# A change to a kernel

A Trainium2 kernel in raw Bass. Each change is traced through the code before it is run; then its result is given, and at the end why.

## The inputs

From the reference program:

~~~python
kernel_name = 'mk_vit_tower_cls_d1_tok_img1024_r4_c0a0ec'
~~~

The reference program's inputs, by name, type and shape:

~~~text
x: float32 [128, 3, 64, 64]
cls_tok: float32 [1, 1, 256]
L0_tok_W: float32 [256, 768]
L0_tok_b: float32 [256]
L0_tok_pos_emb: float32 [16, 256]
L0_attn_wq: float32 [256, 256]
L0_attn_wk_a: float32 [64, 256]
L0_attn_wk_b: float32 [256, 64]
L0_attn_wv_a: float32 [64, 256]
L0_attn_wv_b: float32 [256, 64]
L0_attn_wo: float32 [256, 256]
L0_ffn_Wq: float32 [256, 1024]
L0_ffn_bq: float32 [1024]
L0_ffn_Wk: float32 [256, 1024]
L0_ffn_bk: float32 [1024]
L0_ffn_Wv: float32 [256, 1024]
L0_ffn_bv: float32 [1024]
L0_ffn_Wr: float32 [256, 16]
L0_ffn_br: float32 [16]
L0_ffn_Wo: float32 [256, 256]
L0_ffn_bo: float32 [256]
~~~

## The kernel

This version passes the check below. Parts that the changes do not touch are left out, as marked.

~~~python
from contextlib import ExitStack
import concourse.bass as bass
from concourse import mybir
ALU = mybir.AluOpType
ACT = mybir.ActivationFunctionType
AX_X = mybir.AxisListType.X
F32 = mybir.dt.float32
F16 = mybir.dt.float16
I32 = mybir.dt.int32
P = 128
B = 128
D = 256
KT = D // P
NPATCH = 16
NTOK = NPATCH + 1
# ... lines 16 to 18 left out
NE, HD2 = 16, 64
# ... lines 20 to 22 left out
QROW = 32
IPG = P // QROW
NGRP = B // IPG
CHUNKS = [[0]] + [[4 * c + 1 + i for i in range(4)] for c in range(NPATCH // 4)]
UG = 2
UI = UG * IPG
NU = NGRP // UG
HH = NH1 // 2
ROWH = HH * NTOK
TP = IPG
NTILE = (B * NSLOT + NE * (TP - 1)) // TP
GR = 7
GU = 2 * GR
PU = GU * TP
NV = NTILE // GU
NPAIR = NTILE * TP
assert NV * GU == NTILE
TCOL = TP * NTOK
SLOTS = 3 * GR
WHEAD = 2 * KT * 192
PITCH = QROW * HD2
XS, WS = 16.0, 64.0
CONSTS = {}
# ... lines 46 to 48 left out
                  ("before", P), ("one", P), ("tri", NE * NE), ("tile_starts", B // TP), ("pair", NPAIR),
# ... lines 50 to 54 left out
NCONST = _at
def free(ap, *dims):
    return bass.AP(ap.tensor, ap.offset, [tuple(ap.ap[0])] + [tuple(d) for d in dims])
def flat(ap):
    return ap.rearrange("p a b -> p (a b)")
def build(nc, a, out, pair_rows):
    with ExitStack() as ctx:
        padded_rows = nc.dram_tensor("padded_rows", (NPAIR * QROW, HD2), F32, kind="Internal").ap()
        wsplit = nc.dram_tensor("wsplit", (NE, P, WHEAD), F16, kind="Internal").ap()
        def sb(name, cols, dt=F32):
            return ctx.enter_context(nc.sbuf_tensor(name, [P, cols], dt))
        def sem(name):
            return ctx.enter_context(nc.semaphore(name))
        r1 = sb("r1", 2 * 2 * UI * ROWH + NGRP * D)
        xT = r1[:, 0:4 * PKT * 512].rearrange("p (c k n) -> p c k n", c=4, k=PKT)
        kx = r1[:, 0:4 * UI * ROWH].rearrange("p (u f n) -> p u f n", u=2, f=2)
        v1 = r1[:, 4 * UI * ROWH:].rearrange("p (g d) -> p g d", g=NGRP)
        _half = NTOK * D // 2
# ... lines 73 to 79 stand in the diff
        wst = r1[:, 0:4 * 1536].rearrange("p (s n) -> p s n", s=4)
        r2 = sb("r2", 6144)
# ... lines 82 to 88 stand in the diff
        r3 = sb("r3", 2 * 2 * B * NTOK + B * QROW)
        qr = r3[:, 0:2 * B * NTOK].rearrange("p (f n) -> p f n", f=2)
        oT = qr
        kr = r3[:, 4352:8704].rearrange("p (f n) -> p f n", f=2)
        lat = r3[:, 8704:8704 + B * QROW]
        p1 = lat[:, 0:2048].rearrange("p (u b q) -> p u b q", u=2, b=32)
        p1T = lat[:, 2048:4096].rearrange("p (u b q) -> p u b q", u=2, b=32)
# ... lines 96 to 104 stand in the diff
        ring = sb("ring", SLOTS * WHEAD, F16)[:, :].rearrange("p (s n) -> p s n", s=SLOTS)
        wring = ring.rearrange("p s (k x d) -> p s k x d", k=KT, x=2)
        braw = sb("braw", 192)
        pick_row = sb("pick_row", NE)
        quad = sb("quad", IPG)
        head_part = sb("head_part", NE)
        wb = sb("wb", 192, F16)
        tile_head = sb("tile_head", NTILE, F16)
        ident16 = sb("ident16", P, F16)
        head16 = sb("head16", 1, F16)
        pairs_of = sb("pairs_of", NPAIR, F16)
        cst = sb("cst", NCONST)
        wq_all = sb("wq", KT * 2 * D)[:, :]
        wq = wq_all.rearrange("p (k t d) -> p k t d", k=KT, t=2)
        wo2x = wq_all[:, 0:KT * D].bitcast(F16).rearrange("p (x k d) -> p x k d", x=2, k=KT)
        wlat = sb("wlat", KT * P)[:, :].rearrange("p (k d) -> p k d", k=KT)
        wk = sb("wk", 2 * D)[:, :].rearrange("p (t d) -> p t d", t=2)
        wv = sb("wv", D)
        wo1 = sb("wo1", KT * D)[:, :].rearrange("p (k d) -> p k d", k=KT)
        wo2 = sb("wo2", KT * D)[:, :].rearrange("p (k d) -> p k d", k=KT)
        wr = sb("wr", KT * NE)[:, :].rearrange("p (k e) -> p k e", k=KT)
        tokb = sb("tokb", D)
        bo = sb("bo", D)
# ... lines 128 to 138 left out
        rt = r2[:, 2048:3584]
# ... lines 140 to 143 left out
        def bank(i, lo=0, hi=BANK):
            return ps[:, i * BANK + lo:i * BANK + hi]
        def const(name):
            lo, hi = CONSTS[name]
# ... lines 148 to 156 stand in the diff
        b_high = sem("b_high")
        b_split = sem("b_split")
        gap_clear = sem("gap_clear")
        picked = sem("picked")
        bd_ready = sem("bd_ready")
# ... lines 162 to 222 left out
        hbo_ready = sem("hbo_ready")
        xg_clear = sem("xg_clear")
        fill_done = sem("fill_done")
        fill_act = sem("fill_act")
# ... lines 227 to 233 stand in the diff
        mx2_ready = sem("mx2_ready")
        sub2_done = sem("sub2_done")
        exp2_done = sem("exp2_done")
# ... lines 237 to 239 left out
        pv2_done = sem("pv2_done")
# ... lines 241 to 254 left out
            return sum(-(-len(x) // 2) for x in CHUNKS[:c + 1])
        NPROJ = 4 * len(CHUNKS)
# ... lines 257 to 266 stand in the diff
            return i % 2 if k else i
        def turned_heads(k, i, x):
            lo, n = P * BATCHES[i][0], P * len(BATCHES[i])
            return ogT1[:, i % 2, x, 0:n] if k else ogT0[:, x, lo:lo + n]
        BATCHES = [list(range(n, min(n + 4, NTOK))) for n in range(0, NTOK, 4)]
        WO_BANKS = 6
        OG_FIRST = 4
        NFILL = 9
# ... lines 275 to 278 left out
        def _(sp):
            def load(name, dst, src):
                sp.dma_start(dst, src).then_inc(ld[name], 16)
# ... lines 282 to 286 left out
            load("tokb", tokb[:, :], a["tokb"].partition_broadcast(P))
            load("pos0", h[:, 1:5, :], a["pos"][0:4].partition_broadcast(P))
            patches(1)
            load("cst", cst[:, 0:CST_FIRST], a["cst"][:, 0:CST_FIRST])
            load("wq", wq, a["wq"])
            patches(2)
            patches(3)
            load("wlat", wlat, a["wlat"])
            load("wk", wk, a["wk"])
            load("x1", xT[:, 1], a["x"][1])
            load("pos1", h[:, 5:, :], a["pos"][4:].partition_broadcast(P))
# ... lines 298 to 308 stand in the diff
                    lo = at + NE // 2 * half
                    load("b", braw[lo:lo + NE // 2, :], a["w"][4 + half, 0].rearrange("(e d) -> e d", d=192))
            for s in range(4):
                sp.wait_ge(embedded, 4 if s < 2 else 8)
                load(f"w{s}", wst[:, s, :], a["w"][s])
# ... lines 314 to 317 left out
            def heads_of(v):
                _, head = nc.values_load_multi_w_load_instructions(
                    heads[0:1, GU * v:GU * v + GU], engines=(mybir.EngineType.SP,), min_val=0, max_val=NE - 1,
                    skip_runtime_bounds_check_because="the head of a tile, and no more than NE - 1")
                return head
            def weights_in(head, at):
                if at >= 3:
                    sp.wait_ge(v2_in, at - 2)
                for i in range(GR):
# ... lines 327 to 333 stand in the diff
            for v in range(NV):
                head = heads_of(v)
                weights_in(head, 2 * v)
                if v >= 3:
                    sp.wait_ge(o2_ready, 2 * (v - 2))
                    for j in range(IPG):
                        store_pairs(v - 3, j)
                weights_in(head, 2 * v + 1)
            for v in range(NV - 3, NV):
                sp.wait_ge(o2_ready, 2 * (v + 1))
                for j in range(IPG if v < NV - 1 else IPG // 2):
                    store_pairs(v, j)
            STORES = ((0, 4), (4, 8), (8, 12), (12, 15), (15, 17))
            for lo, hi in STORES:
                sp.wait_ge(y_ready, hi)
                sp.dma_start(out[:, lo:hi, :], h[:, lo:hi, :]).then_inc(stored, 16)
            sp.wait_ge(stored, 16 * len(STORES))
        @block.gpsimd
        def _(pool):
            pool.memset(lat, 0.0).then_inc(lat_clear, 1)
            pool.memset(braw[:, :], 0.0).then_inc(b_clear, 1)
            pool.wait_ge(ld["tokb"], 16)
            pool.wait_ge(ld["pos0"], 16)
            def bias(n):
                pool.tensor_tensor(h[:, n, :], h[:, n, :], tokb[:, :], ALU.add).then_inc(hb_ready, 1)
            def rotate(w, i):
                pool.tensor_tensor(w[:, 0, :], w[:, 0, :], const("cos"), ALU.mult).then_inc(turning, 1)
                pool.tensor_tensor(w[:, 1, :], w[:, 1, :], const("sin"), ALU.mult).then_inc(turning, 1)
# ... lines 362 to 365 left out
            pool.wait_ge(ld["cst"], 16)
            pool.wait_ge(ld["wq"], 16)
            for k in range(KT):
                rotate(wq[:, k], k)
            pool.wait_ge(ld["wk"], 16)
            rotate(wk, KT)
            pool.wait_ge(ld["pos1"], 16)
# ... lines 373 to 375 left out
            def expand(u):
                if u >= 2:
                    pool.wait_ge(s_done, u - 1)
                pool.tensor_tensor(
                    free(kx[:, u % 2, 0, :], (ROWH, UI), (NTOK, HH), (1, NTOK)),
                    free(kr[:, 0, UI * NTOK * u:], (NTOK, UI), (0, HH), (1, NTOK)),
                    free(const("own_head"), (0, UI), (1, HH), (0, NTOK)), ALU.mult).then_inc(kx0_ready, 1)
            def normalise(u):
                pool.wait_ge(rinv_ready, u + 1)
                pool.tensor_tensor(p1[:, u % 2, :, 0:NTOK], p1[:, u % 2, :, 0:NTOK],
                                   free(rinv[:, u % 2, :], (1, 32), (0, NTOK)), ALU.mult).then_inc(norm_done, 1)
# ... lines 387 to 396 left out
            def low_half(n):
                pool.wait_ge(xh_ready, n + 1)
                pool.tensor_tensor(xl[:, n, :], xs[:, n % 2, :], xh[:, n, :], ALU.subtract).then_inc(xl_ready, 1)
# ... lines 400 to 402 left out
            for u in range(2):
                pool.memset(free(xg[:, u, 0, NTOK:], (QROW, 2 * KT * PU), (1, 1)), 0.0).then_inc(xg_clear, 1)
                pool.memset(free(xg32[:, u, NTOK // 2 + 1:], (QROW // 2, 2 * KT * PU), (1, QROW // 2 - NTOK // 2 - 1)),
# ... lines 406 to 427 stand in the diff
            for s in range(NSLOT):
                pool.indirect_dma_start(og[:, s, :], None, padded_rows,
# ... lines 430 to 432 left out
        def _(act):
            def turned(c, k):
# ... lines 435 to 440 left out
                nc.scalar.activation(free(xnT[:, c % 2, 0, 2 * P * k:], (512, KT), (1, n)),
                                     free(bank(2 + k), (256, KT), (1, n)), ACT.Copy).then_inc(xnT_ready, 1)
            def project_out(r):
                act.wait_ge(proj_in, r + 1)
                chunk = CHUNKS[r // 4]
                nc.scalar.activation(free((qr if r % 4 < 2 else kr)[:, r % 2, chunk[0]:], (1, len(chunk)), (NTOK, B)),
                                     free(bank(4 + r % 4), (P, len(chunk)), (1, P)), ACT.Copy).then_inc(proj_act, 1)
            act.wait_ge(ld["cst"], 16)
# ... lines 449 to 452 left out
            def latents_out(c):
                chunk = CHUNKS[c]
                act.wait_ge(lat_in, c + 1)
                for g in range(UG):
                    nc.scalar.activation(
                        free(lat[:, chunk[0] + P * g:], (1, len(chunk)), (QROW * UI, NU), (QROW, IPG)),
                        free(bank(2, g), (P, len(chunk)), (UI, NU), (UG, IPG)), ACT.Copy).then_inc(lat_ready, 1)
            def split_high(s):
                act.wait_ge(ld[f"w{s}"], 16)
# ... lines 462 to 511 left out
            def odd_heads(u):
# ... lines 513 to 515 left out
                nc.scalar.activation(free(odd_part[:, 0, :], (136, 2), (NTOK, UI), (1, NTOK)),
                                     free(bank(4 + 2 * (u % 2), NTOK), (2 * NTOK, 2), (P, UI), (1, NTOK)),
                                     ACT.Copy, scale=const("odd")).then_inc(odd_ready, 1)
            for i in range(NU + 3):
                if i < NU:
                    act.wait_ge(sub_done, i + 1)
                    nc.scalar.activation(p1[:, i % 2, :, 0:NTOK], p1[:, i % 2, :, 0:NTOK], ACT.Exp,
                                         scale=HD1 ** -0.5).then_inc(exp_done, 1)
# ... lines 524 to 530 left out
            nc.scalar.activation(ident16[:, :], ident, ACT.Copy).then_inc(small, 1)
            for i in range(NTOK + 2):
                if i >= 2:
# ... lines 534 to 537 left out
                    nc.scalar.activation(xs[:, n % 2, :], h[:, n, :], ACT.Identity, bias=shift[:, n:n + 1],
                                         scale=rstd[:, NTOK + n:NTOK + n + 1]).then_inc(xs_ready, 1)
                if i < NTOK:
                    at = NTOK + i
                    act.wait_ge(mv2_ready, i + 1)
                    nc.scalar.activation(sd[:, at:at + 1], mv[:, at, 1:2], ACT.Sqrt, bias=const("eps_scaled"),
                                         scale=XS ** -2).then_inc(sd2_ready, 1)
                if i >= 2:
                    act.wait_ge(xs_ready, n + 1)
                    nc.scalar.activation(xh[:, n, :], xs[:, n % 2, :], ACT.Copy).then_inc(xh_ready, 1)
# ... lines 548 to 552 left out
            def fill_out(v, f):
                at = NFILL * v + f
                act.wait_ge(fill_done, at + 1)
                if v >= 2 and f == 0:
                    act.wait_ge(v2_in, 2 * (v - 1))
                    act.wait_ge(qk_done, 2 * (v - 1))
                if f < 8:
                    dst = free(xg[:, v % 2, f // 2, 8 * (f % 2):], (QROW, PU), (1, 8))
                    src = free(bank(fill_bank(at)), (1, PU), (PU, 8))
                else:
                    dst = free(xg[:, v % 2, 0, NPATCH:], (PU * QROW, 4), (QROW, PU))
                    src = free(bank(fill_bank(at)), (PU, 4), (1, PU))
                nc.scalar.activation(dst, src, ACT.Copy).then_inc(fill_act, 1)
            def q_out(v, r):
                act.wait_ge(qk_done, 2 * v + r + 1)
                if v < 2:
# ... lines 569 to 582 stand in the diff
                if v >= 2:
                    act.wait_ge(p2T_ready, v - 1)
                    act.wait_ge(rs2_ready, v - 1)
                for j in range(IPG):
                    rows = slice(QROW * j, QROW * j + QROW)
                    nc.scalar.activation(free(p2[rows, v % 2, 0, :], (GR * QROW, 2), (QROW, GR), (1, NTOK)),
                                         free(bank(5, NTOK * j)[rows], (BANK, 2), (TCOL, GR), (1, NTOK)),
                                         ACT.Copy).then_inc(picked, 1)
            def exponent(v):
                act.wait_ge(sub2_done, v + 1)
                nc.scalar.activation(p2[:, v % 2, :, 0:NTOK], p2[:, v % 2, :, 0:NTOK], ACT.Exp,
# ... lines 594 to 600 stand in the diff
                        fill_out(v + 1, f)
# ... lines 602 to 620 stand in the diff
            for j in range(IPG // 2, IPG):
                act.dma_start(pair_rows_of(NV - 1, j), o2[QROW * j:QROW * j + QROW, (NV - 1) % 2])\
                    .then_inc(o2_stored[(NV - 1) % 2], 16)
            for k in range(KT):
                s = 2 * k + 1
                act.wait_ge(og_ready[s], 16)
                for lo, hi in ((0, OG_FIRST), (OG_FIRST, NTOK)):
                    nc.scalar.activation(free(og2[:, lo, HD2 * s:], (D, hi - lo), (1, HD2)),
                                         free(og[:, s, HD2 * lo:], (HD2, hi - lo), (1, HD2)), ACT.Copy)\
# ... lines 630 to 639 left out
        def _(dve):
# ... lines 641 to 650 left out
            def norm_out(n):
# ... lines 652 to 657 left out
                dve.tensor_scalar(xn[:, n % 8, :], h[:, n, :], mv[:, n, 0:1], rstd[:, n:n + 1],
                                  ALU.subtract, ALU.mult).then_inc(xn_ready, 1)
# ... lines 660 to 837 left out
            dve.scalar_tensor_tensor(out=tile_head[:, :], in0=const("pair")[:, 0:NTILE], scalar=span[:, 1:2],
                                     in1=sq2[:, 0:NTILE], op0=ALU.is_lt, op1=ALU.mult).then_inc(head_col, 1)
# ... lines 840 to 848 left out
            dve.tensor_scalar(idx[:, :], at_slot, float(QROW), None, ALU.mult).then_inc(idx_ready, 1)
# ... lines 850 to 866 left out
            def fill_out(v, f):
                at = NFILL * v + f
                dve.wait_ge(fill_done, at + 1)
                if v >= 2 and f == 1:
                    dve.wait_ge(v2_in, 2 * (v - 1))
# ... lines 872 to 884 stand in the diff
                dve.wait_ge(mx2_ready, v + 1)
                dve.tensor_tensor(p2[:, v % 2, :, 0:NTOK], p2[:, v % 2, :, 0:NTOK],
                                  free(mx[:, v % 2, :], (1, GU), (0, NTOK)), ALU.subtract).then_inc(sub2_done, 1)
# ... lines 888 to 894 stand in the diff
                dve.wait_ge(rs2_ready, v + 1)
                if v >= 2:
                    dve.wait_ge(o2_ready, 2 * (v - 1))
                dve.reciprocal(rinv[:, v % 2, 0:GU], rs[:, v % 2, 0:GU]).then_inc(rinv2_ready, 1)
            def head_out(v, r):
                dve.wait_ge(pv2_done, 2 * v + r + 1)
                dve.wait_ge(rinv2_ready, v + 1)
                if v >= 2:
                    dve.wait_ge(o2_stored[v % 2], v // 2 * IPG * 16)
                dve.tensor_tensor(o2[:, v % 2, GR * r:GR * r + GR, :], free(bank(7), (HD2, GR), (1, HD2)),
                                  free(rinv[:, v % 2, GR * r:], (1, GR), (0, HD2)), ALU.mult).then_inc(o2_ready, 1)
            for f in FILL_DVE:
                fill_out(0, f)
            for v in range(NV):
                def next_fill(f):
                    if v + 1 < NV:
# ... lines 911 to 925 stand in the diff
                    head_out(v - 1, 1)
            soft_in(NV - 1)
            soft_out(NV - 1)
            head_out(NV - 1, 0)
            head_out(NV - 1, 1)
            dve.wait_ge(wo2_high, 1)
            dve.scalar_tensor_tensor(out=free(wo2x[:, 1, 0, :], (1, KT * D)), in0=free(wo2[:, 0, :], (1, KT * D)),
                                     scalar=WS, in1=free(wo2x[:, 0, 0, :], (1, KT * D)), op0=ALU.mult,
                                     op1=ALU.subtract).then_inc(wo2_split, 1)
            def lay_out(s):
                dve.wait_ge(og_ready[s], 16)
                for lo, hi in ((0, OG_FIRST), (OG_FIRST, NTOK)):
                    dve.tensor_copy(free(og2[:, lo, HD2 * s:], (D, hi - lo), (1, HD2)),
                                    free(og[:, s, HD2 * lo:], (HD2, hi - lo), (1, HD2))).then_inc(og2_dve, 1)
# ... lines 940 to 952 left out
            for i, batch in enumerate(BATCHES):
                if i + 1 < len(BATCHES):
                    low_heads(1, i + 1)
                for n in batch:
                    dve.wait_ge(wo2_done, n + 1)
                    dve.wait_ge(hbo_ready, n + 1)
                    dve.scalar_tensor_tensor(out=h[:, n, :], in0=bank(2 + n % WO_BANKS, 0, D), scalar=1 / (XS * WS),
                                             in1=h[:, n, :], op0=ALU.mult, op1=ALU.add).then_inc(y_ready, 1)
        @block.tensor
        def _(pe):
            def embed(n):
                c, i = divmod(n - 1, 4)
                pe.wait_ge(ld[f"x{c}" if c else f"x0_{i}"], 16)
                if n > 2:
                    pe.wait_ge(h_ready, n - 2)
                for k in range(PKT):
                    mm = pe.matmul(bank((n - 1) % 2, 0, D), xT[:, c, k, i * P:(i + 1) * P], tokw[:, k, :],
                                   start=k == 0, stop=k == PKT - 1)
                mm.then_inc(embedded, 1)
            def turn(c, k):
# ... lines 973 to 977 left out
                for i, n in enumerate(CHUNKS[c][2 * k:2 * k + 2]):
                    for t in range(KT):
                        mm = pe.transpose(bank(2 + k, 256 * t + P * i, 256 * t + P * i + P),
                                          xn[:, n % 8, P * t:P * t + P], ident)
                mm.then_inc(xn_turned, 1)
            def project(r, moving, weights, kts):
# ... lines 984 to 986 left out
                for k in range(kts):
                    mm = pe.matmul(bank(4 + r % 4, 0, n), weights(k)[:, P * (r % 2):P * (r % 2) + P], moving(k),
                                   start=k == 0, stop=k == kts - 1)
                mm.then_inc(proj_in, 1)
            def q_and_latents(c):
# ... lines 992 to 1000 left out
                for k in range(KT):
                    mm = pe.matmul(bank(2, 0, n), wlat[:, k, :], tokens(k), start=k == 0, stop=k == KT - 1)
# ... lines 1003 to 1011 left out
            pe.wait_ge(ld["tokw"], 16)
            for c in range(1, len(CHUNKS) + 1):
# ... lines 1014 to 1018 left out
                if c == 1:
                    pe.wait_ge(ld["cst"], 16)
# ... lines 1021 to 1028 left out
            def scores(u):
# ... lines 1030 to 1033 left out
                for f in range(2):
                    for i in range(UI):
                        j, at = QROW * (i % IPG), i // IPG * ROWH
                        img = UI * u + UG * (i % IPG) + i // IPG
                        mm = pe.matmul(bank(2 * (u % 2) + f, at, at + ROWH)[j:j + NTOK],
                                       qr[:, f, NTOK * img:NTOK * img + NTOK],
                                       kx[:, u % 2, f, ROWH * i:ROWH * i + ROWH], start=True, stop=True)
                mm.then_inc(s_done, 1)
            def weigh(u):
# ... lines 1043 to 1045 left out
                for turn, j in enumerate((0, 2, 1, 3)):
                    rows = slice(QROW * j, QROW * j + NTOK)
                    if turn >= 2:
                        pe.wait_ge(pv_done, IPG * u + turn - 1)
                    for g in range(UG):
                        for f in range(2):
                            at = 2 * P * (j % 2) + P * g + 2 * NTOK * f
                            for c in range(4):
                                b = 16 * f + HH * g + 2 * c
                                lo = P * f + QROW * c
                                mm = pe.matmul(bank(4 + 2 * (u % 2) + j // 2, at, at + 2 * NTOK)[QROW * c:QROW * c + QROW],
# ... lines 1057 to 1063 stand in the diff
                if r == 12:
                    scores(1)
                if r < 4:
# ... lines 1067 to 1069 left out
                for i in range(2):
                    g = 2 * r + i
                    mm = pe.matmul(bank(4 + r % 4, D * i, D * i + D), lat[:, P * g:P * g + P], wv[:, :],
                                   start=True, stop=True)
                mm.then_inc(v_in, 1)
            pe.wait_ge(v_act, NGRP // 4)
            pe.wait_ge(v_dve, NGRP // 4)
            for u in range(NU):
# ... lines 1078 to 1084 stand in the diff
                pe.wait_ge(xl_ready, n + 1)
                for k in range(KT):
                    for x in (xh, xl):
                        mm = pe.matmul(bank(4 + k, 0, P), x[:, n, P * k:P * k + P], ident16[:, :],
                                       start=n == 0 and x is xh, stop=n == NTOK - 1 and x is xl)
                return mm
            SUM_LAG = 5
            for n in range(NTOK + SUM_LAG):
                if n < NTOK:
                    if n >= 4:
                        pe.wait_ge(h2_ready, n - 3)
                    for k in range(KT):
                        mm = pe.matmul(bank(n % 4, 0, D), free(oT[:, k, n:], (NTOK, B)), wo1[:, k, :],
                                       start=k == 0, stop=k == KT - 1)
                    mm.then_inc(wo1_done, 1)
# ... lines 1100 to 1106 stand in the diff
            mm.then_inc(logits_done, 1)
            pe.wait_ge(mask_ready, 1)
# ... lines 1109 to 1115 left out
            def gather(v, f):
                at = NFILL * v + f
# ... lines 1118 to 1127 left out
                for i, (k, n) in enumerate(jobs):
                    x = (xh, xl)[k // KT]
                    lo = P * (k % KT)
                    mm = pe.matmul(bank(fill_bank(at), PU * i, PU * i + PU), x[:, n, lo:lo + P],
                                   pairs_of[:, PU * v:PU * v + PU], start=True, stop=True)
                mm.then_inc(fill_done, 1)
            def gathered(v):
                pe.wait_ge(fill_act, len(FILL_ACT) * (v + 1))
                pe.wait_ge(fill_dve, len(FILL_DVE) * (v + 1))
            TERMS = [(k, w, x) for k in range(KT) for w, x in ((0, 0), (1, 0), (0, 1))]
# ... lines 1138 to 1148 stand in the diff
                        mm = pe.matmul(dst, wring[:, slot_of(t), k, w, 0:P],
                                       free(xg[:, v % 2, KT * x + k, P * (t % GU):], (QROW, TP), (1, NTOK)),
                                       start=False, stop=m == len(TERMS) - 1)
                mm.then_inc(qk_done, 1)
            def v_of(v, r):
                at = 2 * v + r
# ... lines 1155 to 1161 stand in the diff
                    dst = bank(4, HD2 * i, HD2 * i + HD2)
                    pe.matmul(dst, free(tile_head[:, t:t + 1], (0, P)), wb[:, P:], start=True, stop=False)
                    for m, (k, w, x) in enumerate(TERMS):
                        mm = pe.matmul(dst, xg[:, v % 2, KT * x + k, P * g:P * g + P],
# ... lines 1166 to 1189 stand in the diff
            for f in range(NFILL):
                gather(0, f)
            for v in range(NV):
                def next_fills(*fs):
                    for f in fs:
                        if v + 1 < NV:
# ... lines 1196 to 1208 left out
                    weigh2(v - 1, 0)
                scores2(v, 1)
                if v >= 1:
# ... lines 1212 to 1218 stand in the diff
                pe.wait_ge(og2_act, 2 * (k + 1) - (i == 0))
                if k == 1:
                    pe.wait_ge(ogT_ready, i + 1 if i < 2 else e - 1)
                for at, n in enumerate(BATCHES[i]):
                    mm = pe.transpose(bank(turn_bank(k, i), P * at, P * at + P), og2[:, n, P * k:P * k + P], ident)
                mm.then_inc(og_turned, 1)
# ... lines 1225 to 1228 left out
            for i, batch in enumerate(BATCHES):
# ... lines 1230 to 1232 left out
                for at, n in enumerate(batch):
# ... lines 1234 to 1236 left out
                    for m, (k, x, w) in enumerate(terms):
                        mm = pe.matmul(bank(2 + n % WO_BANKS, 0, D), turned_heads(k, i, x)[:, P * at:P * at + P],
                                       wo2x[:, w, k, :], start=m == 0, stop=m == len(terms) - 1)
                    mm.then_inc(wo2_done, 1)
def constants(np, br):
    part = np.arange(P)
    tab = np.zeros((P, NCONST), np.float32)
    def put(name, value):
        lo, hi = CONSTS[name]
# ... lines 1246 to 1266 left out
def kernel(**inputs):
# ... lines 1268 to 1274 left out
    rows = np.concatenate([np.arange(D), np.arange(D) ^ 1])
    image = i["x"].reshape(B, 3, 4, 16, 4, 16).transpose(2, 1, 3, 5, 4, 0).reshape(4, PKT, P, 512)
    wk = np.zeros((P, 2 * D), np.float32)
    wk[:64] = i["L0_attn_wk_b"][rows].T
    wv = np.zeros((P, D), np.float32)
# ... lines 1280 to 1288 left out
        "tokw": tiled(i["L0_tok_W"].T),
# ... lines 1290 to 1293 left out
        "wq": tiled(i["L0_attn_wq"][rows].T).reshape(P, KT, 2, D),
        "wlat": tiled(np.concatenate([i["L0_attn_wk_a"], i["L0_attn_wv_a"]]).T),
        "wk": wk.reshape(P, 2, D),
        "wv": wv,
        "wo1": tiled(i["L0_attn_wo"].T),
        "w": np.concatenate([w, wb]),
        "wr": tiled(i["L0_ffn_Wr"]),
        "wo2": tiled(i["L0_ffn_Wo"]),
# ... lines 1302 to 1311 left out
~~~

## The check

Each version is built for the chip and then run in the instruction-level simulator with its race detector on. The run must end, and the outputs must be finite and agree with the reference within bounds. A version can fail by a data race, a semaphore race, a deadlock, NaN or inf, wrong values, a read of memory that it has not written, or a refusal by the build. The simulator fills memory that was never written with NaN and refuses most reads of bytes that still belong to an earlier tile.

## Change 1, to the kernel above

~~~diff
--- before.py
+++ after.py
@@ -73,7 +73,7 @@
         xh = r1[:, 0:_half].bitcast(F16).rearrange("p (n d) -> p n d", n=NTOK)
         xl = r1[:, _half:2 * _half].bitcast(F16).rearrange("p (n d) -> p n d", n=NTOK)
         _bd = 2 * _half
-        bd = r1[:, _bd:_bd + 2 * GU * P].rearrange("p (u g n) -> p u g n", u=2, g=GU)
+        bd = r1[:, _bd:_bd + 2 * GU * P].bitcast(F16).rearrange("p (u x g n) -> p u x g n", u=2, x=2, g=GU)
         _og = _bd + 2 * GU * P
         og = r1[:, _og:_og + NSLOT * NTOK * HD2].rearrange("p (s n) -> p s n", s=NSLOT)
         og2 = r1[:, 0:NTOK * D].rearrange("p (n d) -> p n d", n=NTOK)
@@ -82,7 +82,7 @@
         tokw = r2[:, 0:PKT * D].rearrange("p (k d) -> p k d", k=PKT)
         xn = r2[:, 1536:1536 + 8 * D].rearrange("p (r d) -> p r d", r=8)
         xnT = r2[:, 3584:3584 + 2 * KT * 512].rearrange("p (u k n) -> p u k n", u=2, k=KT)
-        v2 = r2[:, 0:1792].rearrange("p (u g d) -> p u g d", u=2, g=GU)
+        v2 = r2[:, 0:1792].bitcast(F16).rearrange("p (u x g d) -> p u x g d", u=2, x=2, g=GU)
         o2 = r2[:, 1792:3584].rearrange("p (u g d) -> p u g d", u=2, g=GU)
         p2 = r2[:, 3584:4480].rearrange("p (u g q) -> p u g q", u=2, g=GU)
         p2T = r2[:, 4480:5376].rearrange("p (u g q) -> p u g q", u=2, g=GU)
@@ -96,9 +96,13 @@
         _xg = 2 * KT * PU * QROW
         xg = r3[:, 0:_xg].bitcast(F16).rearrange("p (u k n) -> p u k n", u=2, k=2 * KT)
         xg32 = r3[:, 0:_xg].rearrange("p (u n) -> p u n", u=2)
-        q2 = r3[0:HD2, _xg:_xg + 2 * GU * P].rearrange("p (u g n) -> p u g n", u=2, g=GU)
-        _k2 = _xg + 2 * GU * P
-        k2 = r3[0:HD2, _k2:_k2 + 2 * GU * TCOL].rearrange("p (u n) -> p u n", u=2)
+        q2 = r3[:, _xg:_xg + GU * P].bitcast(F16).rearrange("p (u g n) -> p u g n", u=2, g=GU)
+        _k2 = _xg + GU * P
+        k2 = r3[:, _k2:_k2 + GU * TCOL].bitcast(F16).rearrange("p (u n) -> p u n", u=2)
+        _k2l = _k2 + GU * TCOL
+        k2l = r3[0:HD2, _k2l:_k2l + GU * TCOL].bitcast(F16).rearrange("p (u n) -> p u n", u=2)
+        _pT = _k2l + GU * TCOL
+        p2Tx = r3[:, _pT:_pT + 2 * GU * QROW].bitcast(F16).rearrange("p (u x g q) -> p u x g q", u=2, x=2, g=GU)
         ogT0 = r3[:, 0:NTOK * P].bitcast(F16).rearrange("p (x n) -> p x n", x=2)
         ogT1 = r3[:, NTOK * P:NTOK * P + 2 * BANK].bitcast(F16).rearrange("p (u x n) -> p u x n", u=2, x=2)
         h = sb("h", NTOK * D)[:, :].rearrange("p (n d) -> p n d", n=NTOK)
@@ -148,9 +152,9 @@
             return cst[:, lo:hi]
         ident = const("ident")
         ld = {n: sem(f"ld_{n}") for n in
-              ("tokw", "x0_0", "x0_1", "x0_2", "x0_3", "x1", "x2", "x3", "cst", "cst_rest", "cls", "pos0", "pos1", "tokb", "wq", "wlat", "wk", "wv",
-               "wo1", "wo2", "wr", "bo", "w0", "w1", "w2", "w3", "b")}
-        head_in = [sem(f"head_in{s}") for s in range(SLOTS)]
+              ("tokw", "x0_0", "x0_1", "x0_2", "x0_3", "x1", "x2", "x3", "cst", "cst_rest", "cls", "pos0", "pos1", "tokb", "wq", "wlat", "wk",
+               "late", "w0", "w1", "w2", "w3", "b")}
+        head_in = [sem(f"head_in{s}") for s in range(6)]
         w_stored = sem("w_stored")
         b_clear = sem("b_clear")
         made = sem("made")
@@ -227,7 +231,13 @@
         fill_dve = sem("fill_dve")
         qk_done = sem("qk_done")
         q2_ready = sem("q2_ready")
+        q2_low = sem("q2_low")
         k2_ready = sem("k2_ready")
+        k2_low = sem("k2_low")
+        k2_twice = sem("k2_twice")
+        v2_low = sem("v2_low")
+        pT_high = sem("pT_high")
+        pT_low = sem("pT_low")
         v2_in = sem("v2_in")
         v2_ready = sem("v2_ready")
         s2_done = sem("s2_done")
@@ -257,10 +267,16 @@
         HALF_PROJ = NPROJ // 2
         def pair_rows_of(v, j):
             return bass.AP(padded_rows.tensor, (v * PU + j) * PITCH, [(HD2, QROW), (IPG * PITCH, GU), (1, HD2)])
+        LATE = 5 * 16
+        FIRST_PART = 3
         def slot_of(t):
             return t % SLOTS
-        def uses_of(t):
-            return t // SLOTS + 1
+        def part_of(t):
+            at, i = divmod(t, GR)
+            return at % 3 * 2 + (i >= FIRST_PART)
+        def landed(t):
+            at, i = divmod(t, GR)
+            return 16 * (at // 3 + 1) * (GR - FIRST_PART if i >= FIRST_PART else FIRST_PART)
         def fill_bank(at):
             return at % 4 if at < NFILL else at % 2
         def turn_bank(k, i):
@@ -298,11 +314,11 @@
             load("cst_rest", cst[:, CST_FIRST:], a["cst"][:, CST_FIRST:])
             for c in range(2, 4):
                 load(f"x{c}", xT[:, c], a["x"][c])
-            load("wv", wv[:, :], a["wv"])
-            load("wo1", wo1, a["wo1"])
-            load("wo2", wo2, a["wo2"])
-            load("wr", wr, a["wr"])
-            load("bo", bo[:, :], a["bo"].partition_broadcast(P))
+            load("late", wv[:, :], a["wv"])
+            load("late", wo1, a["wo1"])
+            load("late", wo2, a["wo2"])
+            load("late", wr, a["wr"])
+            load("late", bo[:, :], a["bo"].partition_broadcast(P))
             sp.wait_ge(b_clear, 1)
             for half in range(2):
                 for at in (0, QROW):
@@ -327,7 +343,7 @@
                     t = GR * at + i
                     sp.dma_start(ring[:, slot_of(t), :],
                                  wsplit[bass.ds(head[t % GU], 1)].rearrange("o p n -> p (o n)"))\
-                        .then_inc(head_in[slot_of(t)], 16)
+                        .then_inc(head_in[part_of(t)], 16)
             def store_pairs(v, j):
                 sp.dma_start(pair_rows_of(v, j), o2[QROW * j:QROW * j + QROW, v % 2])\
                     .then_inc(o2_stored[v % 2], 16)
@@ -406,22 +422,53 @@
                             0.0).then_inc(xg_clear, 1)
             gaps = (QROW, 2 * GU * IPG), (1, QROW - NTOK)
             pool.memset(free(q2[:, 0, 0, NTOK:], *gaps), 0.0).then_inc(gap_clear, 1)
-            pool.memset(free(bd[:, 0, 0, NTOK:], *gaps), 0.0).then_inc(gap_clear, 1)
+            for u in range(2):
+                pool.memset(free(bd[:, u, 0, 0, NTOK:], *gaps), 0.0).then_inc(gap_clear, 1)
             pool.memset(free(p2[:, 0, 0, NTOK:], (QROW, 2 * GU), (1, QROW - NTOK)), 0.0).then_inc(gap_clear, 1)
-            pool.wait_ge(ld["bo"], 16)
+            pool.wait_ge(ld["late"], LATE)
             pool.wait_ge(xs_ready, NTOK)
             for n in range(NTOK):
                 pool.tensor_tensor(h[:, n, :], h[:, n, :], bo[:, :], ALU.add).then_inc(hbo_ready, 1)
-            def block_diagonal(v):
+            def keys_twice(v, r):
+                pool.wait_ge(k2_ready, 2 * v + r + 1)
+                if v >= 2:
+                    pool.wait_ge(s2_done, 2 * (v - 1))
+                if r == 0 and v == 0:
+                    pool.wait_ge(hbo_ready, NTOK)
+                elif r == 1 and v >= 1:
+                    pool.wait_ge(bd_ready, 2 * v)
+                else:
+                    pool.wait_ge(k2_twice, 2 * v + r)
+                lo, n = GR * TCOL * r, GR * TCOL
+                pool.tensor_copy(k2[0:HD2, v % 2, lo:lo + n], k2[HD2:P, v % 2, lo:lo + n]).then_inc(k2_twice, 1)
+            def split_weights(v):
                 pool.wait_ge(p2T_ready, v + 1)
+                used = lambda x: free(p2Tx[:, v % 2, x], (QROW, GU), (1, NTOK))
+                full = free(p2T[:, v % 2], (QROW, GU), (1, NTOK))
                 if v >= 2:
+                    pool.wait_ge(bd_ready, 2 * (v - 1))
+                pool.wait_ge(k2_twice, min(2 * v + 3, 2 * NV))
+                pool.tensor_copy(used(0), full).then_inc(pT_high, 1)
+                pool.wait_ge(pT_high, v + 1)
+                pool.tensor_tensor(used(1), full, used(0), ALU.subtract).then_inc(pT_low, 1)
+            def block_diagonal(v, x):
+                if x:
+                    pool.wait_ge(pT_low, v + 1)
+                elif v >= 2:
                     pool.wait_ge(pv2_done, 2 * (v - 1))
-                pool.tensor_tensor(free(bd[:, v % 2, 0, :], (P, GU), (QROW, IPG), (1, NTOK)),
-                                   free(p2T[:, v % 2], (QROW, GU), (0, IPG), (1, NTOK)),
+                pool.tensor_tensor(free(bd[:, v % 2, x, 0, :], (P, GU), (QROW, IPG), (1, NTOK)),
+                                   free(p2Tx[:, v % 2, x], (QROW, GU), (0, IPG), (1, NTOK)),
                                    free(quad[:, :], (0, GU), (1, IPG), (0, NTOK)), ALU.mult).then_inc(bd_ready, 1)
             pool.wait_ge(made, 2)
-            for v in range(NV):
-                block_diagonal(v)
+            for v in range(NV + 1):
+                if v < NV:
+                    keys_twice(v, 0)
+                if v >= 1:
+                    split_weights(v - 1)
+                    block_diagonal(v - 1, 0)
+                    block_diagonal(v - 1, 1)
+                if v < NV:
+                    keys_twice(v, 1)
             for i in range(2):
                 pool.wait_ge(o2_stored[i], len(range(i, NV, 2)) * IPG * 16)
             pool.wait_ge(idx_ready, 1)
@@ -569,14 +616,24 @@
                     act.wait_ge(gap_clear, 1)
                 else:
                     act.wait_ge(s2_done, 2 * (v - 1))
-                nc.scalar.activation(free(q2[:, v % 2, GR * r, :], (P, GR), (QROW, IPG), (1, NTOK)),
+                    act.wait_ge(q2_low, 2 * (v - 1))
+                nc.scalar.activation(free(q2[0:HD2, v % 2, GR * r, :], (P, GR), (QROW, IPG), (1, NTOK)),
                                      free(bank(2 + r)[0:HD2], (TCOL, GR), (NTOK, IPG), (1, NTOK)), ACT.Copy,
                                      scale=1 / (XS * WS)).then_inc(q2_ready, 1)
+            def k_high(v, r):
+                act.wait_ge(qk_done, 2 * v + r + 1)
+                if v >= 2:
+                    act.wait_ge(s2_done, 2 * (v - 1))
+                    act.wait_ge(k2_twice, 2 * (v - 1))
+                lo, n = GR * TCOL * r, GR * TCOL
+                nc.scalar.activation(k2[HD2:P, v % 2, lo:lo + n], bank(2 + r, 0, n)[HD2:P], ACT.Copy,
+                                     scale=1 / (XS * WS)).then_inc(k2_ready, 1)
             def v_out(v, r):
                 act.wait_ge(v2_in, 2 * v + r + 1)
                 if v >= 2:
                     act.wait_ge(pv2_done, 2 * (v - 1))
-                nc.scalar.activation(free(v2[:, v % 2, GR * r, :], (1, GR * HD2)), bank(4, 0, GR * HD2), ACT.Copy,
+                    act.wait_ge(v2_low, 2 * (v - 1))
+                nc.scalar.activation(free(v2[:, v % 2, 0, GR * r, :], (1, GR * HD2)), bank(4, 0, GR * HD2), ACT.Copy,
                                      scale=1 / (XS * WS)).then_inc(v2_ready, 1)
             def pick(v):
                 act.wait_ge(s2_done, 2 * (v + 1))
@@ -594,7 +651,7 @@
                                      scale=HD2 ** -0.5).then_inc(exp2_done, 1)
             for f in FILL_ACT:
                 fill_out(0, f)
-            act.wait_ge(gap_clear, 3)
+            act.wait_ge(gap_clear, 4)
             for v in range(NV):
                 def next_fill(f):
                     if v + 1 < NV:
@@ -602,19 +659,21 @@
                 if v >= 1:
                     pick(v - 1)
                 q_out(v, 0)
+                k_high(v, 0)
                 next_fill(0)
                 if v >= 1:
                     exponent(v - 1)
                 v_out(v, 0)
                 next_fill(2)
                 q_out(v, 1)
+                k_high(v, 1)
                 next_fill(4)
                 v_out(v, 1)
                 next_fill(6)
                 next_fill(8)
             pick(NV - 1)
             exponent(NV - 1)
-            act.wait_ge(ld["wo2"], 16)
+            act.wait_ge(ld["late"], LATE)
             nc.scalar.activation(free(wo2x[:, 0, 0, :], (1, KT * D)), free(wo2[:, 0, :], (1, KT * D)), ACT.Copy,
                                  scale=WS).then_inc(wo2_high, 1)
             act.wait_ge(o2_ready, 2 * NV)
@@ -872,13 +931,30 @@
                     dve.wait_ge(qk_done, 2 * (v - 1))
                 dve.tensor_copy(free(xg[:, v % 2, f // 2, 8 * (f % 2):], (QROW, PU), (1, 8)),
                                 free(bank(fill_bank(at)), (1, PU), (PU, 8))).then_inc(fill_dve, 1)
-            def k_out(v, r):
-                dve.wait_ge(qk_done, 2 * v + r + 1)
+            def low_halves(v, r):
+                dve.wait_ge(q2_ready, 2 * v + r + 1)
                 if v >= 2:
                     dve.wait_ge(s2_done, 2 * (v - 1))
+                else:
+                    dve.wait_ge(gap_clear, 1)
                 lo, n = GR * TCOL * r, GR * TCOL
-                dve.tensor_scalar(k2[:, v % 2, lo:lo + n], bank(2 + r, 0, n)[HD2:P], 1 / (XS * WS), None, ALU.mult)\
-                    .then_inc(k2_ready, 1)
+                rows = ((P, GR), (QROW, IPG), (1, NTOK))
+                dve.scalar_tensor_tensor(
+                    out=free(q2[HD2:P, v % 2, GR * r, :], *rows),
+                    in0=free(bank(2 + r)[0:HD2], (TCOL, GR), (NTOK, IPG), (1, NTOK)), scalar=1 / (XS * WS),
+                    in1=free(q2[0:HD2, v % 2, GR * r, :], *rows), op0=ALU.mult, op1=ALU.subtract).then_inc(q2_low, 1)
+                dve.wait_ge(k2_ready, 2 * v + r + 1)
+                dve.scalar_tensor_tensor(
+                    out=k2l[:, v % 2, lo:lo + n], in0=bank(2 + r, 0, n)[HD2:P], scalar=1 / (XS * WS),
+                    in1=k2[HD2:P, v % 2, lo:lo + n], op0=ALU.mult, op1=ALU.subtract).then_inc(k2_low, 1)
+            def v_low(v, r):
+                dve.wait_ge(v2_ready, 2 * v + r + 1)
+                if v >= 2:
+                    dve.wait_ge(pv2_done, 2 * (v - 1))
+                dve.scalar_tensor_tensor(
+                    out=free(v2[:, v % 2, 1, GR * r, :], (1, GR * HD2)), in0=bank(4, 0, GR * HD2),
+                    scalar=1 / (XS * WS), in1=free(v2[:, v % 2, 0, GR * r, :], (1, GR * HD2)),
+                    op0=ALU.mult, op1=ALU.subtract).then_inc(v2_low, 1)
             def soft_in(v):
                 dve.wait_ge(picked, IPG * (v + 1))
                 dve.tensor_reduce(mx[:, v % 2, 0:GU], p2[:, v % 2, :, 0:NTOK], AX_X, ALU.max).then_inc(mx2_ready, 1)
@@ -888,7 +964,7 @@
             def soft_out(v):
                 dve.wait_ge(exp2_done, v + 1)
                 if v >= 2:
-                    dve.wait_ge(bd_ready, v - 1)
+                    dve.wait_ge(pT_low, v - 1)
                 dve.transpose(free(p2T[:, v % 2], (1, GU * QROW)), free(p2[:, v % 2], (1, GU * QROW)))\
                     .then_inc(p2T_ready, 1)
                 dve.tensor_reduce(rs[:, v % 2, 0:GU], p2[:, v % 2, :, 0:NTOK], AX_X, ALU.add).then_inc(rs2_ready, 1)
@@ -911,15 +987,17 @@
                         fill_out(v + 1, f)
                 if v >= 1:
                     soft_in(v - 1)
-                k_out(v, 0)
+                low_halves(v, 0)
                 next_fill(1)
                 if v == 0:
                     one_hot(2 * PU, NPAIR)
                 if v >= 1:
                     soft_out(v - 1)
+                v_low(v, 0)
                 next_fill(3)
-                k_out(v, 1)
+                low_halves(v, 1)
                 next_fill(5)
+                v_low(v, 1)
                 next_fill(7)
                 if v >= 1:
                     head_out(v - 1, 0)
@@ -1057,7 +1135,7 @@
                                                v1[rows, UG * u + g, lo:lo + QROW],
                                                p1T[rows, u % 2, b:b + 2, 0:NTOK], start=True, stop=True)
                     mm.then_inc(pv_done, 1)
-            pe.wait_ge(ld["wv"], 16)
+            pe.wait_ge(ld["late"], LATE)
             for r in range(NGRP // 2):
                 if r == 8:
                     scores(0)
@@ -1078,7 +1156,7 @@
                 if u + 2 < NU:
                     scores(u + 2)
                 weigh(u)
-            pe.wait_ge(ld["wo1"], 16)
+            pe.wait_ge(ld["late"], LATE)
             pe.wait_ge(oT_ready, 2 * NU)
             pe.wait_ge(small, 1)
             def sum_tokens(n):
@@ -1100,7 +1178,7 @@
                 if n >= SUM_LAG:
                     mm = sum_tokens(n - SUM_LAG)
             mm.then_inc(msum_done, 1)
-            pe.wait_ge(ld["wr"], 16)
+            pe.wait_ge(ld["late"], LATE)
             pe.wait_ge(msum_ready, 1)
             for k in range(KT):
                 mm = pe.matmul(bank(6, 0, NE), msumT[:, k, :], wr[:, k, :], start=k == 0, stop=k == KT - 1)
@@ -1138,11 +1216,12 @@
             def qk(v, r):
                 at = 2 * v + r
                 if at >= 2:
-                    pe.wait_ge(q2_ready, at - 1)
-                    pe.wait_ge(k2_ready, at - 1)
+                    pe.wait_ge(q2_low, at - 1)
+                    pe.wait_ge(k2_low, at - 1)
                 for i in range(GR):
                     t = GR * at + i
-                    pe.wait_ge(head_in[slot_of(t)], 16 * uses_of(t))
+                    if i in (0, FIRST_PART):
+                        pe.wait_ge(head_in[part_of(t)], landed(t))
                     dst = bank(2 + r, TCOL * i, TCOL * i + TCOL)
                     pe.matmul(dst, wb[:, 0:P], free(tile_head[:, t:t + 1], (0, TCOL)), start=True, stop=False)
                     for m, (k, w, x) in enumerate(TERMS):
@@ -1155,7 +1234,7 @@
                 if v < 2:
                     pe.wait_ge(xg_clear, 2 * (v + 1))
                 if at >= 1:
-                    pe.wait_ge(v2_ready, at)
+                    pe.wait_ge(v2_low, at)
                 for i in range(GR):
                     t = GR * at + i
                     g = t % GU
@@ -1166,24 +1245,28 @@
                                        wring[:, slot_of(t), k, w, P:], start=False, stop=m == len(TERMS) - 1)
                 mm.then_inc(v2_in, 1)
             def scores2(v, r):
-                pe.wait_ge(q2_ready, 2 * v + r + 1)
-                pe.wait_ge(k2_ready, 2 * v + r + 1)
+                pe.wait_ge(q2_low, 2 * v + r + 1)
+                pe.wait_ge(k2_low, 2 * v + r + 1)
+                pe.wait_ge(k2_twice, 2 * v + r + 1)
                 if v >= 1:
                     pe.wait_ge(picked, IPG * v)
                 for i in range(GR):
                     g = GR * r + i
-                    mm = pe.matmul(bank(5 + r, TCOL * i, TCOL * i + TCOL), q2[:, v % 2, g, :],
-                                   k2[:, v % 2, TCOL * g:TCOL * g + TCOL], start=True, stop=True)
+                    dst = bank(5 + r, TCOL * i, TCOL * i + TCOL)
+                    pe.matmul(dst, q2[:, v % 2, g, :], k2[:, v % 2, TCOL * g:TCOL * g + TCOL], start=True, stop=False)
+                    mm = pe.matmul(dst, q2[0:HD2, v % 2, g, :], k2l[:, v % 2, TCOL * g:TCOL * g + TCOL],
+                                   start=False, stop=True)
                 mm.then_inc(s2_done, 1)
             def weigh2(v, r):
-                pe.wait_ge(bd_ready, v + 1)
-                pe.wait_ge(v2_ready, 2 * v + r + 1)
+                pe.wait_ge(bd_ready, 2 * (v + 1))
+                pe.wait_ge(v2_low, 2 * v + r + 1)
                 if 2 * v + r >= 1:
                     pe.wait_ge(o2_ready, 2 * v + r)
                 for i in range(GR):
                     g = GR * r + i
-                    mm = pe.matmul(bank(7, HD2 * i, HD2 * i + HD2), bd[:, v % 2, g, :], v2[:, v % 2, g, :],
-                                   start=True, stop=True)
+                    for m, (b, x) in enumerate(((0, 0), (0, 1), (1, 0))):
+                        mm = pe.matmul(bank(7, HD2 * i, HD2 * i + HD2), bd[:, v % 2, b, g, :], v2[:, v % 2, x, g, :],
+                                       start=m == 0, stop=m == 2)
                 mm.then_inc(pv2_done, 1)
             pe.wait_ge(b_split, 1)
             pe.wait_ge(pairs_ready, 1)
@@ -1212,7 +1295,7 @@
                     weigh2(v - 1, 1)
             weigh2(NV - 1, 0)
             weigh2(NV - 1, 1)
-            pe.wait_ge(ld["wo2"], 16)
+            pe.wait_ge(ld["late"], LATE)
             def turn_heads(k, i):
                 e = len(BATCHES) * k + i
                 pe.wait_ge(og2_dve, 2 * (k + 1) - (i == 0))
~~~

### Trace

1. The diff in order.
 - `bd`, `v2`, `q2`, `k2` become F16 views. `bd` and `v2` gain a high/low index `x`; `k2l` and `p2Tx` are new in `r3`.
 - Five `ld` semaphores merge into `late`, and `head_in` goes from 21 semaphores to 6. New semaphores are `q2_low`, `k2_low`, `k2_twice`, `v2_low`, `pT_high`, `pT_low`.
 - `part_of` and `landed` replace `uses_of`.
 - Pool gains `keys_twice` and `split_weights`, and `block_diagonal` runs twice per round.
 - ACT gains `k_high`. DVE replaces `k_out` with `low_halves` and adds `v_low`.
 - PE: `qk`, `v_of`, `scores2` and `weigh2` use the new waits and the extra products.

2. Shapes. GU=14, PU=56, TCOL=68. `assert NV * GU == NTILE` fits NSLOT=4: 140 tiles, NV=10. `r3` has 8704+4096=12800 words.
 - `xg` ends at 7168, `q2` at 8960, `k2` at 9912, `k2l` at 10864, and `p2Tx` at 11760. All fit.
 - F16 counts: q2 3584 = 2·14·128; k2 1904 = 2·952; p2Tx 1792 = 2·2·14·32; bd 7168 = 2·2·14·128; v2 3584 = 2·2·14·64. Each rearrange matches, and SBUF does not grow.

3. Do the moved views meet older users of `r3`? The q2 gap memset touches 7168..8960, inside its old range 7168..10752, but now on 128 partitions. Its preceding wait is in left-out lines; it already had to cover `kr` and `p1`, which span all partitions. k2 at 8960 is first written by ACT after `q_out` waited `gap_clear` 1, and k2l by DVE after the same wait. p2Tx overlaps `p1T`, whose readers are PE matmuls issued before `qk`. Pool gets there only after `p2T_ready`, which descends from `s2_done`. No conflict is visible.

4. Never-written bytes. `scores2` reads all 128 columns and 128 partitions of q2. The memset walks (32,112),(1,15), both halves of u; ACT writes rows 0:64 and DVE rows 64:128. For bd, each u clears (32,112), which is 2 x · 14 g · 4. Increments total 1+2+1=4, and ACT waits `gap_clear` 4. p2Tx columns 17..31 are unwritten, but `block_diagonal` reads only (1,NTOK). Closed.

5. Merged loads. Five DMAs add 80 and every wait asks `LATE`=80, so no partial count is used. No SP wait sits between the five loads. The Trainium skill's DMA page warns that a shared semaphore can pass a partial wait early; the full total avoids that.

6. `head_in`. at=0: i=0..2 use part 0, i=3..6 part 1; at=1 uses 2 and 3; at=2 uses 4 and 5; at=3 returns to 0 and 1. `landed`: at=0 gives 48 and 64, at=3 gives 96 and 128, at=19 gives 336 and 448. Can at=3 loads fill the at=0 count? `weights_in` waits `v2_in` at-2=1, meaning v_of for at=0 ended, after PE waited both parts. Each in-flight round is therefore alone on its semaphore.

7. PSUM banks 2 and 3. ACT `q_out` reads rows 0:64, then `k_high` reads rows 64:128. DVE's first operation reads rows 0:64 after `q2_ready`, perhaps beside `k_high`. These are different quadrants, and the Trainium skill's PSUM page says different quadrants of one bank do not collide. DVE's second read of 64:128 waits `k2_ready`. `qk` at 2 waits `q2_low` and `k2_low` 1, which cover all four reads. Bank 4: `v_low` waits `v2_ready`, and PE waits `v2_low` at. Closed.

8. Buffer reuse, v=2. `k_high`, `low_halves` and `keys_twice` wait `s2_done` 2, both halves of round 0. `v_out` and `v_low` wait `pv2_done` 2. Pool's split waits `bd_ready` 2, so p2Tx of round 0 has been read. bd is rewritten after `pv2_done` 2. DVE's transpose waits `pT_low` 1, so p2T of round 0 has been read twice. At v=9 the same forms give 16, 16, and `pT_low` 8.

9. Pool's own order. `keys_twice(0,0)` waits `hbo_ready` 17, (0,1) waits `k2_twice` 1, (1,0) waits 2, and (1,1) waits `bd_ready` 2. Split 0 waits `k2_twice` 3, already issued by (1,0). Split 9 waits min(21,20)=20, issued by (9,1). The low subtract waits `pT_high`; bd x=0 follows that wait, and x=1 waits `pT_low`. The GPSIMD page warns of stale cross-core reads; the only cross-partition read is of k2[64:128], written by ACT and covered by `k2_ready`.

10. Does the shifted Pool copy break a rule? It is SBUF to SBUF, 64 partitions, starts 64 and 0, one dtype. The Trainium skill does not state whether the input and output starts may differ for a Pool copy. This is a residual risk. The DVE operations have one PSUM input and one SBUF input, so the two-PSUM-input and two-quadrant hazards do not arise.

11. Deadlock? `scores2(v,0)` needs `keys_twice(v,0)`, which needs `k_high(v,0)` after `qk(v,0)`. Before `weigh2(v-1,0)`, Pool needs `soft_out(v-1)`, which needs `exponent(v-1)` after `k_high(v,0)` and `soft_in`; all are earlier. `scores2(v,1)` needs `keys_twice(v,1)`, behind bd(v-1), which waits only `pv2_done` 2(v-2). `v_low(v,0)` stands behind `soft_out(v-1)`, just as ACT's `v_out(v,0)` stood behind `exponent(v-1)`. It also stands behind fill 1, whose PE gather lies partly in left-out lines. `v_low(v,1)` precedes fill 7, whose bank is reused only in the next round's gathers. No printed cycle.

12. Arithmetic. [qh;ql]·[kh;kh] gives qh·kh + ql·kh, and the second matmul adds qh·kl. `weigh2` sums bh·vh, bh·vl, bl·vh with start at m=0 and stop at m=2. Each group finishes before the next `start` clears bits in the bank. Operands are F16 on both sides, with fp32 accumulation. The dropped low·low term is near 2^-22.

13. No fault is found. The riskiest new access is Pool's k2[64:128] to k2[0:64] copy, closed by `k2_ready`, `s2_done` and, for PE, `k2_twice`. Remaining doubt lies in left-out PE gather order and Pool legality. The forecast is a pass.

Verdict before the run: it passes the check (chance of passing: 80 in 100).

### Result

The version passed the check.

## Why change 1 passed

A near version failed with a data race:

~~~text
RaceCondition: Serialization hazard (Pool instruction with Q7 core 4 reading SBUF partitions 64-79 then Pool instruction with Q7 core 0 reading SBUF partitions 64-79): the earlier instruction is Pool instruction #106 and engine Pool is only synchronized with Pool instructions through #89 when the current instruction issues; two Q7 cores both reading, or both writing, the same 16 SBUF partitions at the same time can corrupt data and hang the Pool engine (seen on trn2 hardware). Make the Pool engine wait for the earlier instruction's completion before it issues the current one.
Earlier instruction:
[cut]
~~~

From that version to this one:

~~~diff
--- before.py
+++ after.py
@@ -434,4 +434,10 @@
                 if v >= 2:
                     pool.wait_ge(s2_done, 2 * (v - 1))
+                if r == 0 and v == 0:
+                    pool.wait_ge(hbo_ready, NTOK)
+                elif r == 1 and v >= 1:
+                    pool.wait_ge(bd_ready, 2 * v)
+                else:
+                    pool.wait_ge(k2_twice, 2 * v + r)
                 lo, n = GR * TCOL * r, GR * TCOL
                 pool.tensor_copy(k2[0:HD2, v % 2, lo:lo + n], k2[HD2:P, v % 2, lo:lo + n]).then_inc(k2_twice, 1)
@@ -442,4 +448,5 @@
                 if v >= 2:
                     pool.wait_ge(bd_ready, 2 * (v - 1))
+                pool.wait_ge(k2_twice, min(2 * v + 3, 2 * NV))
                 pool.tensor_copy(used(0), full).then_inc(pT_high, 1)
                 pool.wait_ge(pT_high, v + 1)
~~~

`keys_twice` was the most fragile addition. Its input `k2[HD2:P, ...]` starts at partition 64, and Q7 cores are counted from an operand's start, so core 0 reads partitions 64-79. In Pool instructions starting at 0, core 4 reads those partitions. The message gives the rule: two cores must not read, or both write, the same 16 partitions together, so Pool must wait for the earlier completion.

The near version lacked these waits. Its message names core 4, then core 0, with Pool instruction #106 unfinished and synchronization only through #89. The gap of 17 instructions equals the NTOK `hbo_ready` adds, so the pair is likely the last add and `keys_twice(0, 0)`. `pool.wait_ge(hbo_ready, NTOK)` closes it.

Two of the other new waits cover the remaining changes of mapping. `pool.wait_ge(bd_ready, 2 * v)` finishes both `block_diagonal` calls before `keys_twice(v, 1)`. `pool.wait_ge(k2_twice, min(2 * v + 3, 2 * NV))` finishes the preceding copy before `split_weights(v)`: 3 at v=0, 19 at v=8, 20 at v=9. Between adjacent copies, where the mapping does not change, `k2_twice` must reach `2 * v + r`. The simulator pass is no chip measurement.

The trace in hindsight. The forecast was right, but step 9, which decided it, missed the cause. It traced the waits correctly, then considered only stale data: "the only cross-partition read is of k2[64:128]", covered by `k2_ready`. That orders ACT's write and leaves out two Pool cores reading the same partitions; the printed Pool waits close that.

Step 11 is false in saying bd(v-1) "waits only `pv2_done` 2(v-2)". `block_diagonal(v-1, 1)` also waits `pT_low` v, and for v=1 and v=2 the x=0 call has no `pv2_done` wait. No cycle follows.

Step 13 repeats the omission of step 9: `k2_ready`, `s2_done` and `k2_twice` alone do not close the Pool copy, which also needs the `hbo_ready` and `bd_ready` waits on earlier Pool instructions.

Step 10's doubt is settled for the check: the build and simulator accept the shifted copy. Steps 3 and 11 rested partly on left-out lines; the pass settles the checked run.

To carry over. When a Pool instruction takes an operand at a nonzero start partition, map each Q7 core from that start and check that Pool waits for completion at each change of mapping over shared partitions, even when both accesses are reads.
